# PSUM bank reassignment for the second graph layer: attention transposes, weighted sums and score terms, with the waits that guard them

A Trainium2 kernel in raw Bass, reviewed for correctness before it was run.

## The reference

~~~python
import numpy as np
import jax
import jax.numpy as jnp
def _softmax(x, axis=-1):
    return jax.nn.softmax(x, axis=axis)
def _gelu(x):
    return jax.nn.gelu(x, approximate=True)
def _silu(x):
    return jax.nn.silu(x)
def _sigmoid(x):
    return jax.nn.sigmoid(x)
def _layernorm(x, axis=-1, eps=1e-05):
    m = jnp.mean(x, axis=axis, keepdims=True)
    v = jnp.var(x, axis=axis, keepdims=True)
    return (x - m) / jnp.sqrt(v + eps)
def _scatter_add(tgt, idx, src, axis=0):
    return tgt.at[idx].add(src)
def _segment_sum(src, seg, n):
    return jax.ops.segment_sum(src, seg, n)
kernel_name = 'mk_adj_resnorm_d2_adj_r2_8b9ff2'
def setup_inputs(seed: int=0):
    np.random.seed(seed)
    _w = jnp.asarray
    def _rec_inputs():
        import jax
        import jax.numpy as jnp
        _gk = jax.random.key(seed)
        x = -0.0001538 + 1 * jax.random.normal(jax.random.fold_in(_gk, 1), (128, 64, 384), jnp.float32)
        _w = (1.0 + jnp.arange(64, dtype=jnp.float32)) ** (-0.5)
        _w = _w / _w.mean()
        _pij = jnp.clip(0.125 * _w[:, None] * _w[None, :], 0.0, 1.0)
        _a = jax.random.uniform(jax.random.fold_in(_gk, 2), (128, 64, 64)) < _pij
        _a = jnp.logical_or(_a, jnp.eye(64, dtype=bool))
        adj = _a
        return (x, adj)
    x, adj = _rec_inputs()
    def _L0_gnn_setup():
        import jax, jax.numpy as jnp
        import numpy as np
        B, S, H = (4, 1024, 384)
        NUM_HEADS = 6
        HEAD_SIZE = H // NUM_HEADS
        NEG = -9000000000000000.0
        def _heads(x):
            b, s, _ = x.shape
            return x.reshape(b, s, NUM_HEADS, HEAD_SIZE).transpose(0, 2, 1, 3)
        key = jax.random.key(seed)
        ks = jax.random.split(key, 10)
        seq_inputs = jax.random.normal(ks[0], (B, S, H), dtype=jnp.float32)
        gm = jax.random.randint(ks[1], (B, S, S), 0, 2) > 0
        graph_mask = gm | jnp.eye(S, dtype=bool)[None]
        sc = 1.0 / np.sqrt(H)
        Wq = jax.random.normal(ks[2], (H, H), dtype=jnp.float32) * sc
        bq = jnp.zeros((H,), dtype=jnp.float32)
        Wk = jax.random.normal(ks[3], (H, H), dtype=jnp.float32) * sc
        bk = jnp.zeros((H,), dtype=jnp.float32)
        Wv = jax.random.normal(ks[4], (H, H), dtype=jnp.float32) * sc
        bv = jnp.zeros((H,), dtype=jnp.float32)
        Wf = jax.random.normal(ks[5], (H, H), dtype=jnp.float32) * sc
        bf = jnp.zeros((H,), dtype=jnp.float32)
        return {'seq_inputs': seq_inputs, 'Wq': Wq, 'bq': bq, 'Wk': Wk, 'bk': bk, 'Wv': Wv, 'bv': bv, 'Wf': Wf, 'bf': bf, 'graph_mask': graph_mask}
    _L0_gnn_all = _L0_gnn_setup()
    _L0_gnn_in = {k: v for k, v in _L0_gnn_all.items() if k in ('Wq', 'bq', 'Wk', 'bk', 'Wv', 'bv', 'Wf', 'bf')}
    del _L0_gnn_all
    def _L1_gnn_setup():
        import jax, jax.numpy as jnp
        import numpy as np
        ATT_HEAD = 12
        IN_DIM = 384
        OUT_DIM = IN_DIM // ATT_HEAD
        LEAKY_ALPHA = 0.2
        B, N = (8, 256)
        key = jax.random.key(seed)
        ks = jax.random.split(key, 8)
        feat_in = jax.random.normal(ks[0], (B, N, IN_DIM), dtype=jnp.float32)
        adj = jax.random.randint(ks[1], (B, N, N), 0, 2) > 0
        lim_W = float(np.sqrt(6.0 / (IN_DIM + OUT_DIM)))
        W = jax.random.uniform(ks[2], (ATT_HEAD, IN_DIM, OUT_DIM), minval=-lim_W, maxval=lim_W, dtype=jnp.float32)
        b = jnp.zeros((OUT_DIM,), dtype=jnp.float32)
        lim_w = float(np.sqrt(6.0 / (OUT_DIM + 1)))
        w_src = jax.random.uniform(ks[3], (ATT_HEAD, OUT_DIM, 1), minval=-lim_w, maxval=lim_w, dtype=jnp.float32)
        w_dst = jax.random.uniform(ks[4], (ATT_HEAD, OUT_DIM, 1), minval=-lim_w, maxval=lim_w, dtype=jnp.float32)
        std_H = float(np.sqrt(2.0 / (IN_DIM + IN_DIM)))
        H_w = jax.random.normal(ks[5], (IN_DIM, IN_DIM), dtype=jnp.float32) * std_H
        H_b = jax.random.normal(ks[6], (IN_DIM,), dtype=jnp.float32) * 0.01
        return {'feat_in': feat_in, 'adj': adj, 'W': W, 'b': b, 'w_src': w_src, 'w_dst': w_dst, 'H_w': H_w, 'H_b': H_b}
    _L1_gnn_all = _L1_gnn_setup()
    _L1_gnn_in = {k: v for k, v in _L1_gnn_all.items() if k in ('W', 'b', 'w_src', 'w_dst', 'H_w', 'H_b')}
    del _L1_gnn_all
    return {'x': x, 'adj': adj, 'L0_gnn_Wq': _L0_gnn_in['Wq'], 'L0_gnn_bq': _L0_gnn_in['bq'], 'L0_gnn_Wk': _L0_gnn_in['Wk'], 'L0_gnn_bk': _L0_gnn_in['bk'], 'L0_gnn_Wv': _L0_gnn_in['Wv'], 'L0_gnn_bv': _L0_gnn_in['bv'], 'L0_gnn_Wf': _L0_gnn_in['Wf'], 'L0_gnn_bf': _L0_gnn_in['bf'], 'L1_gnn_W': _L1_gnn_in['W'], 'L1_gnn_b': _L1_gnn_in['b'], 'L1_gnn_w_src': _L1_gnn_in['w_src'], 'L1_gnn_w_dst': _L1_gnn_in['w_dst'], 'L1_gnn_H_w': _L1_gnn_in['H_w'], 'L1_gnn_H_b': _L1_gnn_in['H_b']}
def reference(x, adj, L0_gnn_Wq, L0_gnn_bq, L0_gnn_Wk, L0_gnn_bk, L0_gnn_Wv, L0_gnn_bv, L0_gnn_Wf, L0_gnn_bf, L1_gnn_W, L1_gnn_b, L1_gnn_w_src, L1_gnn_w_dst, L1_gnn_H_w, L1_gnn_H_b):
    import jax
    import jax.numpy as jnp
    def _L0_gnn_ref(seq_inputs, Wq, bq, Wk, bk, Wv, bv, Wf, bf, graph_mask):
        import jax, jax.numpy as jnp
        import numpy as np
        B, S, H = (4, 1024, 384)
        NUM_HEADS = 6
        HEAD_SIZE = H // NUM_HEADS
        NEG = -9000000000000000.0
        def _heads(x):
            b, s, _ = x.shape
            return x.reshape(b, s, NUM_HEADS, HEAD_SIZE).transpose(0, 2, 1, 3)
        q = _heads(seq_inputs @ Wq + bq)
        k = _heads(seq_inputs @ Wk + bk)
        v = _heads(seq_inputs @ Wv + bv)
        scores = jnp.einsum('bhqd,bhkd->bhqk', q, k) / np.sqrt(HEAD_SIZE)
        bias = jnp.where(graph_mask, 0.0, NEG)[:, None]
        probs = jax.nn.softmax(scores + bias, axis=-1)
        ctx = jnp.einsum('bhqk,bhkd->bhqd', probs, v)
        ctx = ctx.transpose(0, 2, 1, 3).reshape(seq_inputs.shape[0], seq_inputs.shape[1], H)
        return ctx @ Wf + bf
    def _L1_gnn_ref(feat_in, adj, W, b, w_src, w_dst, H_w, H_b):
        import jax, jax.numpy as jnp
        import numpy as np
        ATT_HEAD = 12
        IN_DIM = 384
        OUT_DIM = IN_DIM // ATT_HEAD
        LEAKY_ALPHA = 0.2
        B, N = (8, 256)
        h = jnp.einsum('bnd,ade->bane', feat_in, W)
        th = jnp.tanh(h)
        attn_src = jnp.einsum('bane,aeo->bano', th, w_src)
        attn_dst = jnp.einsum('bane,aeo->bano', th, w_dst)
        attn = attn_src + jnp.swapaxes(attn_dst, 2, 3)
        attn = jnp.where(attn >= 0, attn, LEAKY_ALPHA * attn)
        mask = ~adj[:, None, :, :]
        attn = jnp.where(mask, jnp.float32(-999.0), attn)
        attn = jax.nn.softmax(attn, axis=-1)
        feat_out = jnp.einsum('banm,bame->bane', attn, h) + b
        feat_out = jnp.swapaxes(feat_out, 1, 2).reshape(feat_in.shape[0], feat_in.shape[1], -1)
        feat_out = jax.nn.elu(feat_out)
        gate = jax.nn.sigmoid(feat_in @ H_w.T + H_b)
        return gate * feat_out + (1.0 - gate) * feat_in
    x = _layernorm(x + _L0_gnn_ref(x, L0_gnn_Wq, L0_gnn_bq, L0_gnn_Wk, L0_gnn_bk, L0_gnn_Wv, L0_gnn_bv, L0_gnn_Wf, L0_gnn_bf, adj), axis=-1)
    x = _layernorm(x + _L1_gnn_ref(x, adj, L1_gnn_W, L1_gnn_b, L1_gnn_w_src, L1_gnn_w_dst, L1_gnn_H_w, L1_gnn_H_b), axis=-1)
    return x
_drawn_inputs = setup_inputs
def setup_inputs(seed=0):
    import zlib
    import numpy as np
    out = dict(_drawn_inputs(seed))
    spreads = {'L0_gnn_bq': (0.0, 0.1),
     'L0_gnn_bk': (0.0, 2.0),
     'L0_gnn_bv': (0.0, 0.1),
     'L0_gnn_bf': (0.0, 0.1),
     'L1_gnn_b': (0.0, 0.1)}
    factors = {'L1_gnn_H_b': 33.995}
    for name, (base, spread) in spreads.items():
        noise = np.random.default_rng([zlib.crc32(name.encode()), seed]).standard_normal(out[name].shape)
        drawn = base * np.exp(spread * noise) if base else spread * noise
        out[name] = jnp.asarray(drawn.astype(out[name].dtype))
    for name, factor in factors.items():
        out[name] = (out[name] * factor).astype(out[name].dtype)
    return out
~~~

## The kernel before

This version passed the check below.

Parts that the change does not touch are left out, as marked.

~~~python
import numpy as np
import concourse.bass as bass
from concourse import mybir
from contextlib import ExitStack
def graph_attention_pair(nc, x_tok, x_feat, adj_nodes, wq, bq, wk, bk, wv, bv, wf, bf,
                         w1, b1, w_src, w_dst, hw_t, hb, out):
    F32, F32R, U8 = mybir.dt.float32, mybir.dt.float32r, mybir.dt.uint8
    ALU, ACT, AX = mybir.AluOpType, mybir.ActivationFunctionType, mybir.AxisListType
    P = 128
    TOKENS, D = x_tok.shape
    N = adj_nodes.shape[0]
    KT = D // P
    H0, DH0 = 6, 64
    H1, DH1 = 12, 32
    J0, J1 = H0 // 2, H1 // 2
    G = 2
    B = G * P // N
    C = G * P
    CHUNKS = TOKENS // C
    SCALE = float(DH0) ** -0.5
    NEG = 9000000000000000.0
    MASKED = -999.0
    ALPHA = 0.2
    EPS = 1e-5
    HEADS_PER_TILE = P // DH1
    LAST = 4
    CONSTS = 11
    BIAS_LOADS = 16 * (4 + P // DH1 + 1)
    BIAS0_READY = 7
    scratch = nc.dram_tensor("terms_scratch", (2, 2, J1, 2, C), F32).ap()
    ctx = ExitStack()
    with ctx:
        def sb(name, shape, dt=F32):
            return ctx.enter_context(nc.sbuf_tensor(name, shape, dt))
        def pb(name):
            return ctx.enter_context(nc.psum_tensor(name, [P, 512], F32))
        def sem(name):
            return ctx.enter_context(nc.semaphore(name))
        W = {n: (sb(n + "_hi", [P, KT, D], F32R), sb(n + "_lo", [P, KT, D], F32R))
# ... lines 40 to 121 left out
        s_t1, s_t1_sb, s_t1b_sb, s_pv1, s_neg, s_el, s_u1, s_u2, s_gated, s_z, s_zt = (
            sem(n) for n in ("s_t1", "s_t1_sb", "s_t1b_sb", "s_pv1", "s_neg", "s_el", "s_u1", "s_u2", "s_gated", "s_z", "s_zt"))
        s_bn2, s_mv2, s_ve2, s_rstd2, s_res = (sem(n) for n in ("s_bn2", "s_mv2", "s_ve2", "s_rstd2", "s_res"))
        s_out = [sem("s_out0"), sem("s_out1")]
        stage_0, stage_1, wf_full = (t[:, :, :].rearrange("p j t -> p (j t)")[:, 0:KT * D].rearrange("p (k n) -> p k n", n=D)
                                     for t in (*nbr, a1))
        stages = {"wq": stage_0, "wk": stage_1, "wv": stage_0, "wf": wf_full, "w1": stage_1, "hw": stage_0}
        ORDER = list(stages)
        w_rows = (bv_rep[:, :, :].rearrange("p k t -> p (k t)"), bf_rep[:, :])
        weighted = tuple(t[:, :, :].rearrange("p k t -> p (k t)").rearrange("p (g n) -> p g n", g=G) for t in (el, u))
        def head3(b):
            return b[:, 0:KT * P].rearrange("p (f t) -> p f t", t=P)
        def blocks(t):
# ... lines 135 to 138 left out
            return st0[i][:, what, :, :].rearrange("p g c -> p (g c)")
        def stat0(i, what):
            return stat0_out(i, what).unsqueeze(2).broadcast_to([P, G * 2 * J0, N])
        HALF1 = J1 * B // 2
        def a1_part(part):
            return blocks(a1)[:, part * HALF1:(part + 1) * HALF1, :]
        def stat1_out(what, part):
            return st1[:, what, part * HALF1:(part + 1) * HALF1]
        def stat1(what, part):
            return stat1_out(what, part).unsqueeze(2).broadcast_to([P, HALF1, N])
        def own_part(part):
            return own[:, part * HALF1:(part + 1) * HALF1].unsqueeze(2).broadcast_to([P, HALF1, N])
        def nbr_part(i, part):
            return blocks(nbr[i])[:, part * HALF1:(part + 1) * HALF1, :]
        def p1_blocks(g, halves):
            for heads, bk in ((slice(0, 8), bank[4 + 2 * g]), (slice(8, H1), bank[5 + 2 * g])):
                n = heads.stop - heads.start
                for b in halves:
                    r = slice(b * N, (b + 1) * N)
                    yield p1T[r, g, heads, r], bk[r, 0:n * N].rearrange("p (h q) -> p h q", q=N)
        def upto(T, k, per, n):
            return T * per + (n - k * per)
        def wait(eng, s, T, on, k, per, n):
            if on(k):
                eng.wait_ge(s, upto(T, k, per, n))
        def last(T, on, *uses):
            return [(s, upto(T, k, per, n)) for s, k, per, n in uses if on(k)][:1]
        def wait_last(eng, T, on, *uses):
            for s, v in last(T, on, *uses):
                eng.wait_ge(s, v)
        def wait_apart(eng, *waits):
            values = [(s, v if isinstance(v, int) else eng.compute_val(v)) for s, v in waits]
            eng.wait_ge(s_const, CONSTS)
            for s, v in values:
                eng.wait_ge(s, v)
        def dma_count(sems, T, par, on, k, times=1):
            c = (par + k) % 2
            return [(sems[c], T * (8 * times) + (16 * times - 8 * times * (k + c)))] if on(k) else []
        def wait_dma(eng, sems, T, par, on, k, times=1):
            for s, v in dma_count(sems, T, par, on, k, times):
# ... lines 179 to 194 left out
        def _(sp):
# ... lines 196 to 199 left out
            def load_biases():
                for col, b in ((bq_col, bq), (bk_col, bk), (bv_col, bv), (hb_col, hb)):
                    sp.dma_start(col[:, :], b.rearrange("(k p) -> p k", p=P), allow_slow_non_contiguous=True).then_inc(s_bias_load, 16)
                for q in range(HEADS_PER_TILE):
                    sp.dma_start(b1_col[q * DH1:(q + 1) * DH1, :], b1.rearrange("(e o) -> e o", o=1), allow_slow_non_contiguous=True).then_inc(s_bias_load, 16)
                sp.dma_start(bf_rep[:, :], bf.rearrange("(o n) -> o n", o=1).broadcast_to([P, D])).then_inc(s_bias_load, 16)
            def load_term_weights():
# ... lines 207 to 230 left out
            def exchange(T, par, on, k):
# ... lines 232 to 234 left out
                wait(sp, s_own_t, T, on, k + 2, 1, 1)
                wait(sp, s_terms_sb, T, on, k, 1, 1)
                sp.dma_start(scratch[i].rearrange("k j h t -> (k j h) t"), terms[0:2 * H1, :]).then_inc(s_scratch, 16)
                wait(sp, s_scratch, T, on, k, 16, 16)
                for half in range(2):
# ... lines 240 to 244 left out
            def step(T, par, on):
# ... lines 246 to 260 left out
                if on(4):
                    i, tok = par, offset(T, 4)
                    wait(sp, s_res, T, on, 4, 2, 2)
                    sp.dma_start(out[bass.ds(tok, C), :].rearrange("(g p) n -> p g n", p=P),
                                 res[i][:, :, :]).then_inc(s_out[i], 16)
# ... lines 266 to 281 left out
        def _(pool):
            pool.memset(ident[:, :], 0.0).then_inc(s_const, 1)
            pool.memset(ones[:, :], 1.0).then_inc(s_const, 1)
            pool.memset(masked_val[:, :], MASKED).then_inc(s_const, 1)
            pool.memset(score_terms[:, :, :], 0.0).then_inc(s_const, 1)
            pool.memset(power[:, :], -0.5).then_inc(s_const, 1)
            pool.memset(p0T[:, :, :, :], 0.0).then_inc(s_const, 1)
# ... lines 289 to 301 left out
            def inverse_std(T, on, k, s_moments, s_eps, s_done, n, eps):
                wait(pool, s_moments, T, on, k, 2, 2)
                pool.tensor_tensor(ve[n][:, :], mv[n][:, :, 1], eps, ALU.add).then_inc(s_eps, 1)
                wait(pool, s_eps, T, on, k, 1, 1)
                pool.tensor_tensor(rstd[n][:, :], ve[n][:, :], power[:, :], ALU.pow).then_inc(s_done, 1)
            def step(T, par, on):
                if on(3):
                    wait(pool, s_own, T, on, 3, 1, 1)
                    wait(pool, s_nbr, T, on, 3, 32, 32)
                    wait(pool, s_t1, T, on, 4, 2, 2)
                    pool.tensor_tensor(a1_part(1), nbr_part(1 - par, 1), own_part(1), ALU.add).then_inc(s_add1b, 1)
                if on(2):
                    wait(pool, s_x1t_sb, T, on, 2, 2, 2)
                    wait(pool, s_gate, T, on, 3, 3, 3)
                    pool.tensor_tensor(x1l[:, :, :], x1T[par][:, :, :], x1h[:, :, :].bitcast(F32), ALU.subtract).then_inc(s_x1l, 1)
# ... lines 317 to 322 left out
                if on(2):
# ... lines 324 to 326 left out
                    for kind in range(2):
                        wait(pool, (s_u1, s_z)[kind], T, on, 4, (2, 1)[kind], (2, 1)[kind])
                        wait(pool, s_reduced, T, on, 3, 2, kind + 1)
                        pool.tensor_tensor(weighted[kind], th[:, :, :], w_rows[kind].unsqueeze(1).broadcast_to([P, G, D]),
# ... lines 331 to 334 left out
                if on(4):
                    inverse_std(T, on, 4, s_mv2, s_ve2, s_rstd2, 1, eps_last[:, :])
                    wait(pool, s_rstd2, T, on, 4, 1, 1)
                    wait(pool, s_res, T, on, 5, 2, 2)
                    pool.tensor_tensor(ve[1][:, :], mv[1][:, :, 0], rstd[1][:, :], ALU.mult).then_inc(s_mean2, 1)
                    wait(pool, s_mean2, T, on, 4, 1, 1)
# ... lines 341 to 346 left out
                if on(0):
# ... lines 348 to 351 left out
                    pool.tensor_tensor(xb[par][:, :, :], xtok[par][:, :, :],
                                       bias0[:, :].unsqueeze(1).broadcast_to([P, G, D]), ALU.add).then_inc(s_xb, 1)
                    wait(pool, s_rec0, T, on, 0, 1, 1)
                    pool.tensor_tensor(s0_all(par), s0_all(par), stat0(par, 2), ALU.mult).then_inc(s_p0, 1)
# ... lines 356 to 358 left out
        def _(act):
            act.wait_ge(s_const, CONSTS)
            def high_half(n):
                act.wait_ge(s_wload[n], 16)
                act.activation(W[ORDER[n]][0][:, :, :], stages[ORDER[n]], ACT.Copy).then_inc(s_high, 1)
            act.activation(warm[:, :], ones[:, 0:1], ACT.Exp).then_inc(s_warm, 1)
            for n in range(2):
                high_half(n)
            def input_high(T, par, on, k):
                i = (par + k) % 2
                wait_dma(act, s_x_in, T, par, on, k)
                wait(act, s_v, T, on, k + 2, 2, 2)
                act.activation(xh[i][:, :, :], xt[i][:, :, :], ACT.Copy).then_inc(s_xh, 1)
            def exp1(T, on, part):
                wait(act, s_sub1, T, on, 3, 2, part + 1)
# ... lines 374 to 379 left out
                wait(act, s_gate, T, on, 2, 3, m + 1)
                wait(act, s_gated, T, on, 4, 1, 1)
                act.activation(gate[par][:, m, :], bank[1 - m % 2][:, 0:C], ACT.Tanh,
                               bias=hb_half[:, m:m + 1], scale=0.5).then_inc(s_gate_sb, 1)
            def probabilities_out(T, on, g):
                wait(act, s_t1, T, on, 3, 2, g + 1)
                wait(act, s_pv1, T, on, 4, 2, g + 1)
                for out_ap, in_ap in p1_blocks(g, (0, 1) if g == 0 else (0,)):
                    act.activation(out_ap, in_ap, ACT.Copy).then_inc((s_t1_sb, s_t1b_sb)[g], 1)
            def step(T, par, on):
                if on(4):
                    for g in range(G):
                        wait(act, s_pv1, T, on, 4, 2, g + 1)
                        wait(act, s_u1, T, on, 5, 2, 2)
                        wait(act, s_reduced, T, on, 3, 2, 1)
                        act.activation(el[:, :, g * P:(g + 1) * P], head3(bank[2 + g]), ACT.Relu,
                                       bias=b1_neg[:, :], scale=-1.0).then_inc(s_neg, 1)
                    wait(act, s_neg, T, on, 4, 2, 2)
                    act.activation(el[:, :, :], el[:, :, :], ACT.Exp, scale=-1.0).then_inc(s_el, 1)
                if on(0):
                    for m in range(KT):
                        wait(act, s_qk, T, on, 0, 3, m + 1)
                        wait(act, s_s0, T, on, 1, 2, 2)
                        b = bank[m % 2]
                        act.activation(qT[:, m, :], b[:, 0:C], ACT.Identity, bias=bq_col[:, m:m + 1]).then_inc(s_qk_sb, 1)
                        act.activation(kT[:, m, :], b[:, C:2 * C], ACT.Identity, bias=bk_col[:, m:m + 1]).then_inc(s_qk_sb, 1)
                    if not on(1):
                        for n in range(3, len(ORDER)):
                            high_half(n)
                if on(2):
                    for g in range(G):
                        wait(act, s_x1t, T, on, 2, 2, g + 1)
                        wait(act, s_gate, T, on, 3, 3, 3)
                        act.activation(x1h[:, :, g * P:(g + 1) * P], head3(bank[2 + g]), ACT.Copy).then_inc(s_x1h, 1)
                    for g in range(G):
                        wait(act, s_z, T, on, 4, 1, 1)
                        act.activation(x1T[par][:, :, g * P:(g + 1) * P], head3(bank[2 + g]), ACT.Copy).then_inc(s_x1t_sb, 1)
                if on(1):
                    for g in range(G):
                        wait(act, s_t0, T, on, 1, 2, g + 1)
                        wait(act, s_pv0, T, on, 2, 2, g + 1)
                        for b in range(2):
                            r = slice(b * N, (b + 1) * N)
                            act.activation(p0T[r, g, :, r], bank[2 + g][r, 0:J0 * P].rearrange("p (h q) -> p h q", q=N),
                                           ACT.Copy).then_inc(s_t0_sb, 1)
                if on(0):
                    for g in range(G):
                        wait(act, s_v, T, on, 0, 2, g + 1)
                        wait(act, s_pv0, T, on, 2, 2, g + 1)
                        act.activation(v[par][:, g, :], bank[1 - g][:, 0:D], ACT.Copy).then_inc(s_v_sb, 1)
                if on(3):
                    exp1(T, on, 0)
                if on(-1):
                    input_high(T, par, on, -1)
                if on(1):
                    for g in range(G):
                        wait(act, s_pv0, T, on, 1, 2, g + 1)
                        wait(act, s_wf, T, on, 2, 2, g + 1)
                        act.activation(ch[:, g, :, :], head3(bank[6 + g]), ACT.Copy).then_inc(s_ch, 1)
                if on(3):
                    exp1(T, on, 1)
                if on(2):
                    for g in range(G):
                        wait(act, s_h, T, on, 2, 2, g + 1)
                        wait(act, s_weighted, T, on, 3, 2, 2)
                        act.activation(th[:, g, :], bank[1 - g][:, 0:D], ACT.Tanh).then_inc(s_th, 1)
                        wait(act, s_pv1, T, on, 4, 2, g + 1)
                        act.activation(h[par][:, g, :], bank[1 - g][:, 0:D], ACT.Copy).then_inc(s_h_sb, 1)
                if on(2):
                    gate_out(T, par, on, 0)
                    gate_out(T, par, on, 1)
                    wait(act, s_terms, T, on, 2, 1, 1)
                    wait(act, s_scratch, T, on, 3, 16, 16)
                    act.activation(terms[:, :], bank[3][0:32, 0:C], ACT.Copy).then_inc(s_terms_sb, 1)
                if on(3):
                    probabilities_out(T, on, 0)
                if on(4):
                    wait(act, s_shift2, T, on, 4, 1, 1)
                    wait_dma(act, s_out, T, par, on, 6)
                    for g in range(G):
                        act.activation(res[par][:, g, :], bank[6 + g][:, 0:D], ACT.Identity,
                                       bias=shift[:, g:g + 1], scale=rstd[1][:, g:g + 1]).then_inc(s_res, 1)
                if on(2):
                    gate_out(T, par, on, 2)
                if on(3):
                    probabilities_out(T, on, 1)
                if on(0):
                    wait(act, s_sub0, T, on, 0, 1, 1)
                    act.activation(s0_all(par), s0_all(par), ACT.Exp).then_inc(s_exp0, 1)
            steps(act, step)
        @block.vector
        def _(dve):
# ... lines 472 to 480 left out
            def terms_of(T, on, kind):
                wait(dve, s_weighted, T, on, 2, 2, kind + 1)
                wait(dve, s_terms, T, on, 3, 1, 1)
                dve.tensor_reduce(score_terms[:, :, kind * H1:(kind + 1) * H1],
                                  weighted[kind].rearrange("p g (h e) -> p g h e", e=DH1), AX.X, ALU.add).then_inc(s_reduced, 1)
            def residual(T, par, on, g):
                wait(dve, s_wf, T, on, 1, 2, g + 1)
                wait(dve, s_xb, T, on, 1, 1, 1)
                wait(dve, s_x1, T, on, 2, 2, 2)
                dve.tensor_tensor(y[:, g, :], bank[1 - g][:, 0:D], xb[1 - par][:, g, :], ALU.add).then_inc(s_y, 1)
            def step(T, par, on):
                if on(4):
                    for g in range(G):
                        wait(dve, s_el, T, on, 4, 1, 1)
                        wait(dve, s_gated, T, on, 5, 1, 1)
                        wait(dve, s_z, T, on, 5, 1, 1)
                        wait(dve, s_reduced, T, on, 3, 2, 2)
                        dve.scalar_tensor_tensor(u[:, :, g * P:(g + 1) * P], el[:, :, g * P:(g + 1) * P], b1_neg1[:, :],
                                                 head3(bank[2 + g]), ALU.add, ALU.max).then_inc(s_u1, 1)
                    wait(dve, s_u1, T, on, 4, 2, 2)
                    dve.scalar_tensor_tensor(u[:, :, :], u[:, :, :], b1_col[:, :], x1T[par][:, :, :],
                                             ALU.add, ALU.subtract).then_inc(s_u2, 1)
                if on(3):
                    wait_dma(dve, s_adj1_in, T, par, on, 3, 2)
                    wait(dve, s_msk1, T, on, 4, 2, 2)
                    dve.tensor_scalar(no_edge[:, :], adj1[1 - par][:, :], 0.0, None, ALU.is_equal).then_inc(s_no_edge, 1)
                    wait(dve, s_own_t, T, on, 3, 1, 1)
                    wait(dve, s_add1b, T, on, 4, 1, 1)
                    dve.tensor_copy(own[:, :], bank[6][:, 0:J1 * B]).then_inc(s_own, 1)
                if on(4):
                    wait(dve, s_u2, T, on, 4, 1, 1)
                    wait(dve, s_gate_sb, T, on, 4, 3, 3)
                    dve.scalar_tensor_tensor(u[:, :, :], gate[par][:, :, :], 1.0, u[:, :, :],
                                             ALU.add, ALU.mult).then_inc(s_gated, 1)
                if on(3):
                    wait(dve, s_own, T, on, 3, 1, 1)
                    wait(dve, s_nbr, T, on, 3, 32, 32)
                    wait(dve, s_t1, T, on, 4, 2, 2)
                    dve.tensor_tensor(a1_part(0), nbr_part(1 - par, 0), own_part(0), ALU.add).then_inc(s_add1, 1)
                if on(4):
                    wait(dve, s_gated, T, on, 4, 1, 1)
                    wait(dve, s_zt, T, on, 5, 2, 2)
                    dve.scalar_tensor_tensor(z[:, :, :], x1T[par][:, :, :], 4.0, u[:, :, :],
                                             ALU.mult, ALU.add).then_inc(s_z, 1)
                if on(3):
                    for part in range(2):
                        wait(dve, (s_add1, s_add1b)[part], T, on, 3, 1, 1)
                        dve.scalar_tensor_tensor(a1_part(part), a1_part(part), ALPHA, a1_part(part),
                                                 ALU.mult, ALU.max).then_inc(s_lrelu, 1)
                        j = slice(part * J1 // 2, (part + 1) * J1 // 2)
                        wait_apart(dve, *last(T, on, (s_lrelu, 3, 2, part + 1)), *last(T, on, (s_no_edge, 3, 1, 1)))
                        dve.copy_predicated(a1[:, j, :], no_edge[:, :].unsqueeze(1).broadcast_to([P, J1 // 2, C]),
                                            masked_val[:, :].unsqueeze(2).broadcast_to([P, J1 // 2, C])).then_inc(s_msk1, 1)
                        wait(dve, s_msk1, T, on, 3, 2, part + 1)
                        dve.tensor_reduce(stat1_out(0, part), a1_part(part), AX.X, ALU.max).then_inc(s_max1, 1)
                if on(0):
                    for g in range(G):
# ... lines 538 to 540 left out
                        dve.scalar_tensor_tensor(s0[par][:, g, :].rearrange("p (j c) -> p j c", c=P), head3(bank[4 + g]), SCALE,
                                                 bias_m[par][:, g * P:(g + 1) * P].unsqueeze(1).broadcast_to([P, J0, P]),
                                                 ALU.mult, ALU.add).then_inc(s_s0_sb, 1)
                if on(3):
                    wait(dve, s_exp1, T, on, 3, 2, 1)
                    dve.tensor_reduce(stat1_out(1, 0), a1_part(0), AX.X, ALU.add).then_inc(s_sum1, 1)
                if on(1):
                    for g in range(G):
                        wait(dve, s_ch, T, on, 1, 2, g + 1)
                        wait(dve, s_wf, T, on, 2, 2, g + 1)
                        dve.tensor_tensor(cl[:, g, :, :], head3(bank[6 + g]), ch[:, g, :, :].bitcast(F32), ALU.subtract).then_inc(s_cl, 1)
                if on(0):
                    wait(dve, s_s0_sb, T, on, 0, 2, 2)
                    dve.tensor_reduce(stat0_out(par, 0), s0_all(par), AX.X, ALU.max).then_inc(s_max0, 1)
                if on(3):
                    wait(dve, s_exp1, T, on, 3, 2, 2)
                    dve.tensor_reduce(stat1_out(1, 1), a1_part(1), AX.X, ALU.add).then_inc(s_sum1, 1)
                    for part in range(2):
                        wait(dve, s_sum1, T, on, 3, 2, part + 1)
                        dve.reciprocal(stat1_out(2, part), stat1_out(1, part)).then_inc(s_rec1, 1)
                if on(4):
# ... lines 562 to 564 left out
                    for g in range(G):
                        wait_apart(dve, *last(T, on, (s_bn2, 4, 2, g + 1)), *last(T, on, (s_res, 5, 2, 2)))
                        dve.bn_aggr(mv[1][:, g, :], ln[1][:, g, :]).then_inc(s_mv2, 1)
                if on(1):
# ... lines 569 to 587 left out
                if on(3):
                    wait(dve, s_t1, T, on, 3, 2, 2)
                    wait(dve, s_pv1, T, on, 4, 2, 2)
                    for out_ap, in_ap in p1_blocks(1, (1,)):
                        dve.tensor_copy(out_ap, in_ap).then_inc(s_t1b_sb, 1)
                if on(1):
                    wait(dve, s_rstd, T, on, 1, 1, 1)
# ... lines 595 to 598 left out
                if on(0):
                    wait(dve, s_exp0, T, on, 0, 1, 1)
                    dve.tensor_reduce(stat0_out(par, 1), s0_all(par), AX.X, ALU.add).then_inc(s_sum0, 1)
                    wait(dve, s_sum0, T, on, 0, 1, 1)
                    dve.reciprocal(stat0_out(par, 2), stat0_out(par, 1)).then_inc(s_rec0, 1)
# ... lines 604 to 610 left out
            dve.tensor_scalar(b1_neg[:, :], b1_col[:, :], -1.0, None, ALU.mult).then_inc(s_prep, 1)
            dve.tensor_scalar(b1_neg1[:, :], b1_col[:, :], -1.0, -1.0, ALU.mult, ALU.add).then_inc(s_prep, 1)
            mask0(-1, 1, lambda k: k == -1, -1)
            for n in range(2, len(ORDER)):
                low_half(n)
            dve.wait_ge(s_prep_mm, 1)
            dve.tensor_tensor(bias0[:, :], bank[7][:, 0:D], bf_rep[:, :], ALU.add).then_inc(s_prep, 1)
            steps(dve, step)
        @block.tensor
        def _(pe):
            def product(out_ap, left, right):
                for k in range(KT):
# ... lines 623 to 625 left out
                    mm = pe.matmul(out_ap, ll, rh, start=False, stop=(k == KT - 1))
                return mm
            def weight(name, cols):
                return lambda k: tuple(w[:, k, cols] for w in W[name])
            def tokens(hi, lo, cols):
                return lambda k: (hi[:, k, cols], lo[:, k, cols])
            def bias_product():
                pe.wait_ge(s_prep, KT)
                pe.wait_ge(s_wload[ORDER.index("wf")], 16)
                for k in range(KT):
                    mm = pe.matmul(bank[7][:, 0:D], bv_rep[:, k, :], wf_full[:, k, :], start=(k == 0), stop=(k == KT - 1))
                mm.then_inc(s_prep_mm, 1)
            def step(T, par, on):
                prev = 1 - par
                for m in range(KT):
                    if on(0):
                        if not on(1):
                            pe.wait_ge(s_split, 2)
                        wait(pe, s_xl, T, on, 0, 1, 1)
                        if m == 0:
                            wait_last(pe, T, on, (s_gate_sb, 3, 3, 2), (s_y, 2, 2, 2), (s_v_sb, 1, 2, 2))
                        elif m == 1:
                            wait_last(pe, T, on, (s_gate_sb, 3, 3, 3), (s_y, 2, 2, 1), (s_v_sb, 1, 2, 1))
                        else:
                            wait(pe, s_qk_sb, T, on, 0, 6, 2)
                        fm = slice(m * P, (m + 1) * P)
                        b = bank[m % 2]
                        product(b[:, 0:C], weight("wq", fm), tokens(xh[par], xl[par], slice(0, C)))
                        product(b[:, C:2 * C], weight("wk", fm), tokens(xh[par], xl[par], slice(0, C))).then_inc(s_qk, 1)
                    if on(3) and m == 1:
                        wait(pe, s_own_row, T, on, 3, 32, 32)
                        wait(pe, s_t1b_sb, T, on, 4, 4, 4)
                        pe.matmul(bank[6][:, 0:J1 * B], own_row[prev][:, :], ident[0:J1 * B, 0:J1 * B],
                                  start=True, stop=True).then_inc(s_own_t, 1)
                if on(2):
                    for g in range(G):
                        wait(pe, s_x1, T, on, 2, 2, g + 1)
                        wait_last(pe, T, on, (s_u1, 4, 2, 2), (s_terms_sb, 3, 1, 1), (s_t0_sb, 2, 4, 2 * g + 2))
                        for f in range(KT):
                            mm = pe.transpose(bank[2 + g][:, f * P:(f + 1) * P], x1[:, g, f * P:(f + 1) * P], ident[:, :])
                        mm.then_inc(s_x1t, 1)
                for g in range(G):
                    if on(0):
                        if not on(1):
                            pe.wait_ge(s_split, 3)
                        if g == 0:
                            wait_last(pe, T, on, (s_t1_sb, 4, 4, 4), (s_s0_sb, 1, 2, 2))
                        wait(pe, s_qk_sb, T, on, 0, 6, 4 + 2 * g)
                        product(bank[1 - g][:, 0:D], tokens(xh[par], xl[par], slice(g * P, (g + 1) * P)),
                                weight("wv", slice(0, D))).then_inc(s_v, 1)
                    if on(1) and g == 0:
                        wait(pe, s_p0, T, on, 1, 1, 1)
                        for g0 in range(G):
                            wait(pe, s_x1t_sb, T, on, 2, 2, g0 + 1)
                            for j in range(J0):
                                mm = pe.transpose(bank[2 + g0][:, j * P:(j + 1) * P], s0[prev][:, g0, j * P:(j + 1) * P], ident[:, :])
                            mm.then_inc(s_t0, 1)
                if on(0):
                    for g in range(G):
                        for j in range(J0):
                            for b in range(2):
                                t = slice(g * P + b * N, g * P + (b + 1) * N)
                                for half in range(2):
                                    r = slice(half * DH0, (half + 1) * DH0)
                                    mm = pe.matmul(bank[4 + g][r, (2 * j + b) * N:(2 * j + b + 1) * N],
                                                   qT[r, j, t], kT[r, j, t], start=True, stop=True)
                        mm.then_inc(s_s0, 1)
                    if not on(1):
                        bias_product()
                if on(1):
                    wait(pe, s_v_sb, T, on, 1, 2, 2)
                    for g in range(G):
                        wait(pe, s_t0_sb, T, on, 1, 4, 2 * g + 2)
                        if g == 0:
                            wait_last(pe, T, on, (s_own, 3, 1, 1), (s_cl, 2, 2, 1))
                        else:
                            wait_last(pe, T, on, (s_t1b_sb, 4, 4, 4), (s_cl, 2, 2, 2))
                        for head in range(H0):
                            r, c = head % 2 * DH0, head * DH0
                            mm = pe.matmul(bank[6 + g][r:r + DH0, head // 2 * P:(head // 2 + 1) * P],
                                           v[prev][:, g, c:c + DH0], p0T[:, g, head, :], start=True, stop=True)
                        mm.then_inc(s_pv0, 1)
                if on(2):
                    if not on(3):
                        pe.wait_ge(s_split, len(ORDER))
                    wait(pe, s_x1l, T, on, 2, 1, 1)
                    for g in range(G):
                        wait_last(pe, T, on, (s_v_sb, 0, 2, g + 1), (s_gate_sb, 3, 3, 3 - g))
                        product(bank[1 - g][:, 0:D], tokens(x1h, x1l, slice(g * P, (g + 1) * P)),
                                weight("w1", slice(0, D))).then_inc(s_h, 1)
                if on(4):
                    wait(pe, s_z, T, on, 4, 1, 1)
                    for g in range(G):
                        wait_last(pe, T, on, (s_cl, 1, 2, g + 1), (s_own, 3, 1, 1), (s_t1b_sb, 4, 4, 4))
                        for f in range(KT):
                            mm = pe.transpose(bank[6 + g][:, f * P:(f + 1) * P], z[:, f, g * P:(g + 1) * P], ident[:, :])
                        mm.then_inc(s_zt, 1)
                if on(1):
                    if not on(2):
                        pe.wait_ge(s_split, 4)
                    for g in range(G):
                        wait(pe, s_cl, T, on, 1, 2, g + 1)
                        wait_last(pe, T, on, (s_h_sb, 2, 2, g + 1), (s_v_sb, 0, 2, g + 1))
                        product(bank[1 - g][:, 0:D], lambda j: (ch[:, g, j, :], cl[:, g, j, :]),
                                weight("wf", slice(0, D))).then_inc(s_wf, 1)
                for m in range(KT):
                    if on(2):
                        if m < 2:
                            wait_last(pe, T, on, (s_y, 1, 2, m + 1), (s_h_sb, 2, 2, m + 1))
                        else:
                            wait(pe, s_gate_sb, T, on, 2, 3, 1)
                        product(bank[1 - m % 2][:, 0:C], weight("hw", slice(m * P, (m + 1) * P)),
                                tokens(x1h, x1l, slice(0, C))).then_inc(s_gate, 1)
                    if on(2) and m == 1:
                        wait(pe, s_reduced, T, on, 2, 2, 2)
                        wait_last(pe, T, on, (s_t0_sb, 1, 4, 4), (s_x1t_sb, 2, 2, 2))
                        for g in range(G):
                            mm = pe.matmul(bank[3][0:32, g * P:(g + 1) * P], score_terms[:, g, :], ident[:, :], start=True, stop=True)
                        mm.then_inc(s_terms, 1)
                    if on(3) and m > 0:
                        g = m - 1
                        wait(pe, s_p1a, T, on, 3, 1, 1)
                        wait(pe, s_p1b, T, on, 3, 1, 1)
                        if g == 0:
                            wait_last(pe, T, on, (s_s0_sb, 0, 2, 2), (s_t1_sb, 4, 4, 4))
                        else:
                            wait_last(pe, T, on, (s_res, 4, 2, 2), (s_cl, 1, 2, 2), (s_own, 3, 1, 1))
                        for j in range(J1):
                            mm = pe.transpose(bank[4 + 2 * g + j // 4][:, j % 4 * P:(j % 4 + 1) * P],
                                              a1[:, j, g * P:(g + 1) * P], ident[:, :])
                        mm.then_inc(s_t1, 1)
                if on(3):
                    for g in range(G):
                        wait(pe, (s_t1_sb, s_t1b_sb)[g], T, on, 3, 4, 4)
                        if g == 0:
                            wait_last(pe, T, on, (s_t0_sb, 1, 4, 2), (s_x1t_sb, 2, 2, 1), (s_u1, 4, 2, 2))
                        else:
                            wait_last(pe, T, on, (s_terms_sb, 2, 1, 1), (s_u1, 4, 2, 2))
                        for head in range(H1):
                            r = head % HEADS_PER_TILE * DH1
                            mm = pe.matmul(bank[2 + g][r:r + DH1, head // HEADS_PER_TILE * P:(head // HEADS_PER_TILE + 1) * P],
                                           h[prev][:, g, head * DH1:(head + 1) * DH1], p1T[:, g, head, :], start=True, stop=True)
                        mm.then_inc(s_pv1, 1)
            pe.wait_ge(s_const, CONSTS)
            steps(pe, step)
INS = ("x_tok", "x_feat", "adj_nodes", "wq", "bq", "wk", "bk", "wv", "bv", "wf", "bf",
       "w1", "b1", "w_src", "w_dst", "hw_t", "hb")
def kernel(x, adj, L0_gnn_Wq, L0_gnn_bq, L0_gnn_Wk, L0_gnn_bk, L0_gnn_Wv, L0_gnn_bv, L0_gnn_Wf, L0_gnn_bf,
           L1_gnn_W, L1_gnn_b, L1_gnn_w_src, L1_gnn_w_dst, L1_gnn_H_w, L1_gnn_H_b):
    import concourse.bacc as bacc
    from concourse.bass_utils import run_bass_kernel_spmd
    graphs, nodes, dim = x.shape
    x_tok = np.ascontiguousarray(np.asarray(x).reshape(graphs * nodes, dim))
    edges = np.ascontiguousarray(np.asarray(adj).transpose(1, 0, 2)).reshape(nodes, graphs * nodes)
    arrays = dict(zip(INS, (
        x_tok, np.ascontiguousarray(x_tok.T), edges,
# ... lines 782 to 787 left out
    args = [nc.dram_tensor(n, a.shape, mybir.dt.from_np(a.dtype), kind="ExternalInput").ap() for n, a in arrays.items()]
    out = nc.dram_tensor("out", x_tok.shape, mybir.dt.float32, kind="ExternalOutput").ap()
# ... lines 790 to 793 left out
~~~

## The change

The change moves the second token group's layer-1 probability transposes from banks 6/7 to banks 2/3, and the layer-1 weighted sums from banks 2/3 to banks 6/7. The transposes then no longer wait for the final layernorm output `s_res` to leave banks 6/7, so they can start earlier. The score terms move to columns `C:2C` of bank 3, because the transposes use only columns `0:C` there. The tensor-engine waits are rewritten for the new owners of each bank.

~~~diff
--- before.py
+++ after.py
@@ -150,9 +150,9 @@
             return own[:, part * HALF1:(part + 1) * HALF1].unsqueeze(2).broadcast_to([P, HALF1, N])
         def nbr_part(i, part):
             return blocks(nbr[i])[:, part * HALF1:(part + 1) * HALF1, :]
         def p1_blocks(g, halves):
-            for heads, bk in ((slice(0, 8), bank[4 + 2 * g]), (slice(8, H1), bank[5 + 2 * g])):
+            for heads, bk in ((slice(0, 8), bank[4 - 2 * g]), (slice(8, H1), bank[5 - 2 * g])):
                 n = heads.stop - heads.start
                 for b in halves:
                     r = slice(b * N, (b + 1) * N)
                     yield p1T[r, g, heads, r], bk[r, 0:n * N].rearrange("p (h q) -> p h q", q=N)
@@ -391,9 +391,9 @@
                     for g in range(G):
                         wait(act, s_pv1, T, on, 4, 2, g + 1)
                         wait(act, s_u1, T, on, 5, 2, 2)
                         wait(act, s_reduced, T, on, 3, 2, 1)
-                        act.activation(el[:, :, g * P:(g + 1) * P], head3(bank[2 + g]), ACT.Relu,
+                        act.activation(el[:, :, g * P:(g + 1) * P], head3(bank[6 + g]), ACT.Relu,
                                        bias=b1_neg[:, :], scale=-1.0).then_inc(s_neg, 1)
                     wait(act, s_neg, T, on, 4, 2, 2)
                     act.activation(el[:, :, :], el[:, :, :], ACT.Exp, scale=-1.0).then_inc(s_el, 1)
                 if on(0):
@@ -449,9 +449,9 @@
                     gate_out(T, par, on, 0)
                     gate_out(T, par, on, 1)
                     wait(act, s_terms, T, on, 2, 1, 1)
                     wait(act, s_scratch, T, on, 3, 16, 16)
-                    act.activation(terms[:, :], bank[3][0:32, 0:C], ACT.Copy).then_inc(s_terms_sb, 1)
+                    act.activation(terms[:, :], bank[3][0:32, C:2 * C], ACT.Copy).then_inc(s_terms_sb, 1)
                 if on(3):
                     probabilities_out(T, on, 0)
                 if on(4):
                     wait(act, s_shift2, T, on, 4, 1, 1)
@@ -495,9 +495,9 @@
                         wait(dve, s_gated, T, on, 5, 1, 1)
                         wait(dve, s_z, T, on, 5, 1, 1)
                         wait(dve, s_reduced, T, on, 3, 2, 2)
                         dve.scalar_tensor_tensor(u[:, :, g * P:(g + 1) * P], el[:, :, g * P:(g + 1) * P], b1_neg1[:, :],
-                                                 head3(bank[2 + g]), ALU.add, ALU.max).then_inc(s_u1, 1)
+                                                 head3(bank[6 + g]), ALU.add, ALU.max).then_inc(s_u1, 1)
                     wait(dve, s_u1, T, on, 4, 2, 2)
                     dve.scalar_tensor_tensor(u[:, :, :], u[:, :, :], b1_col[:, :], x1T[par][:, :, :],
                                              ALU.add, ALU.subtract).then_inc(s_u2, 1)
                 if on(3):
@@ -653,15 +653,16 @@
                         product(b[:, 0:C], weight("wq", fm), tokens(xh[par], xl[par], slice(0, C)))
                         product(b[:, C:2 * C], weight("wk", fm), tokens(xh[par], xl[par], slice(0, C))).then_inc(s_qk, 1)
                     if on(3) and m == 1:
                         wait(pe, s_own_row, T, on, 3, 32, 32)
-                        wait(pe, s_t1b_sb, T, on, 4, 4, 4)
+                        wait(pe, s_u1, T, on, 4, 2, 1)
                         pe.matmul(bank[6][:, 0:J1 * B], own_row[prev][:, :], ident[0:J1 * B, 0:J1 * B],
                                   start=True, stop=True).then_inc(s_own_t, 1)
                 if on(2):
                     for g in range(G):
                         wait(pe, s_x1, T, on, 2, 2, g + 1)
-                        wait_last(pe, T, on, (s_u1, 4, 2, 2), (s_terms_sb, 3, 1, 1), (s_t0_sb, 2, 4, 2 * g + 2))
+                        wait(pe, s_terms_sb, T, on, 3, 1, 1)
+                        wait_last(pe, T, on, (s_t1b_sb, 4, 4, 4), (s_t0_sb, 2, 4, 2 * g + 2))
                         for f in range(KT):
                             mm = pe.transpose(bank[2 + g][:, f * P:(f + 1) * P], x1[:, g, f * P:(f + 1) * P], ident[:, :])
                         mm.then_inc(s_x1t, 1)
                 for g in range(G):
@@ -698,9 +699,9 @@
                         wait(pe, s_t0_sb, T, on, 1, 4, 2 * g + 2)
                         if g == 0:
                             wait_last(pe, T, on, (s_own, 3, 1, 1), (s_cl, 2, 2, 1))
                         else:
-                            wait_last(pe, T, on, (s_t1b_sb, 4, 4, 4), (s_cl, 2, 2, 2))
+                            wait_last(pe, T, on, (s_u1, 4, 2, 2), (s_cl, 2, 2, 2))
                         for head in range(H0):
                             r, c = head % 2 * DH0, head * DH0
                             mm = pe.matmul(bank[6 + g][r:r + DH0, head // 2 * P:(head // 2 + 1) * P],
                                            v[prev][:, g, c:c + DH0], p0T[:, g, head, :], start=True, stop=True)
@@ -715,9 +716,9 @@
                                 weight("w1", slice(0, D))).then_inc(s_h, 1)
                 if on(4):
                     wait(pe, s_z, T, on, 4, 1, 1)
                     for g in range(G):
-                        wait_last(pe, T, on, (s_cl, 1, 2, g + 1), (s_own, 3, 1, 1), (s_t1b_sb, 4, 4, 4))
+                        wait_last(pe, T, on, (s_cl, 1, 2, g + 1), (s_own, 3, 1, 1))
                         for f in range(KT):
                             mm = pe.transpose(bank[6 + g][:, f * P:(f + 1) * P], z[:, f, g * P:(g + 1) * P], ident[:, :])
                         mm.then_inc(s_zt, 1)
                 if on(1):
@@ -739,32 +740,29 @@
                     if on(2) and m == 1:
                         wait(pe, s_reduced, T, on, 2, 2, 2)
                         wait_last(pe, T, on, (s_t0_sb, 1, 4, 4), (s_x1t_sb, 2, 2, 2))
                         for g in range(G):
-                            mm = pe.matmul(bank[3][0:32, g * P:(g + 1) * P], score_terms[:, g, :], ident[:, :], start=True, stop=True)
+                            mm = pe.matmul(bank[3][0:32, C + g * P:C + (g + 1) * P], score_terms[:, g, :], ident[:, :], start=True, stop=True)
                         mm.then_inc(s_terms, 1)
                     if on(3) and m > 0:
                         g = m - 1
                         wait(pe, s_p1a, T, on, 3, 1, 1)
                         wait(pe, s_p1b, T, on, 3, 1, 1)
                         if g == 0:
                             wait_last(pe, T, on, (s_s0_sb, 0, 2, 2), (s_t1_sb, 4, 4, 4))
                         else:
-                            wait_last(pe, T, on, (s_res, 4, 2, 2), (s_cl, 1, 2, 2), (s_own, 3, 1, 1))
+                            wait_last(pe, T, on, (s_t0_sb, 1, 4, 4), (s_x1t_sb, 2, 2, 2), (s_t1b_sb, 4, 4, 4))
                         for j in range(J1):
-                            mm = pe.transpose(bank[4 + 2 * g + j // 4][:, j % 4 * P:(j % 4 + 1) * P],
+                            mm = pe.transpose(bank[4 - 2 * g + j // 4][:, j % 4 * P:(j % 4 + 1) * P],
                                               a1[:, j, g * P:(g + 1) * P], ident[:, :])
                         mm.then_inc(s_t1, 1)
                 if on(3):
                     for g in range(G):
                         wait(pe, (s_t1_sb, s_t1b_sb)[g], T, on, 3, 4, 4)
-                        if g == 0:
-                            wait_last(pe, T, on, (s_t0_sb, 1, 4, 2), (s_x1t_sb, 2, 2, 1), (s_u1, 4, 2, 2))
-                        else:
-                            wait_last(pe, T, on, (s_terms_sb, 2, 1, 1), (s_u1, 4, 2, 2))
+                        wait_last(pe, T, on, (s_res, 4, 2, g + 1), (s_cl, 1, 2, g + 1))
                         for head in range(H1):
                             r = head % HEADS_PER_TILE * DH1
-                            mm = pe.matmul(bank[2 + g][r:r + DH1, head // HEADS_PER_TILE * P:(head // HEADS_PER_TILE + 1) * P],
+                            mm = pe.matmul(bank[6 + g][r:r + DH1, head // HEADS_PER_TILE * P:(head // HEADS_PER_TILE + 1) * P],
                                            h[prev][:, g, head * DH1:(head + 1) * DH1], p1T[:, g, head, :], start=True, stop=True)
                         mm.then_inc(s_pv1, 1)
             pe.wait_ge(s_const, CONSTS)
             steps(pe, step)
~~~

## The check

The check is the build for the chip, then a run in the instruction-level simulator with its race detector on. The run must end, and the outputs must be finite and agree with the reference within bounds. The ways it can end:

A. it passes
B. a data race: two accesses to the same memory (SBUF, PSUM or DRAM) that nothing orders, a PSUM bank conflict among them
C. a semaphore race: a wait that different increments can meet, or an increment or clear that is not ordered with a wait and can change what the wait sees
D. deadlock or hang: instructions wait on each other for ever, whether the build finds the cycle, the simulator stops, or the run times out
E. NaN or inf turns up in an output or on the way
F. wrong values: finite, but they differ from the reference by more than the check allows
G. a read of memory that was never written or still holds another tile's data, or an access out of bounds
H. the build refuses the kernel: no space, an operand or instruction that the hardware rules do not allow, or a check of the builder such as low-precision accumulation
I. the chip stops the program with an error

## The review, before the run

Constants: P=128, N=64, C=256, J1=6, KT=3, 32 chunks. `upto` gives `(T-k)*per+n`, so `wait(.., k, per, n)` names increment n of chunk T-k.

**Addresses.** With g=1, `bank[4 - 2 * g + j // 4]` gives bank 2 for j=0..3 (512 columns) and bank 3 for j=4,5 (columns 0:256). `p1_blocks` reads bank 2 for eight heads and bank 3 for four, 512 and 256 columns, which matches. Writer (`bank[6 + g]` in pv1) and readers (Relu and `s_u1`) agree. Terms are written and read at `C:2C`.

**Banks 6/7.**
- own_t into bank 6 waits for `s_u1` number 1 of chunk T-4. That follows `s_el`, so both the ACT and DVE reads of bank 6 are over. At T=3 it has no wait, but PE already waited for `s_cl` before wf in the previous step.
- pv0 g=0 waits for `s_own`. pv0 g=1 waits for `s_u1` number 2, or `s_cl` during fill.
- zt waits for `s_z`, which follows `s_gated`, `s_u2` and `s_u1`. Dropping `s_t1b_sb` there is therefore safe.
- pv1 waits for `s_res` g+1. That follows `s_shift2` and so both layernorm statistics reads. At T=3 it takes `s_cl` instead.

**Banks 2/3 across steps.** x1t waits for `s_terms_sb` of chunk T-3, needed because its columns 0:384 overlap the terms at 256:384. It also waits for `s_t1b_sb` of chunk T-4, or `s_t0_sb` during fill. t0 follows x1t through `s_x1t_sb`.

**Counts.** `s_t1b_sb` still gets two increments from ACT and two from DVE per chunk. `s_t1_sb` gets four. The partial waits on `s_u1` and `s_res` each count one engine's in-order increments.

**Deadlock.** The early `s_u1` wait needs DVE's first work of step T. That needs `s_el`, which needs pv1 of step T-1, so it depends on nothing later in PE's step T. Moving the `s_res` wait from the transposes to pv1 only relaxes PE.

**Numerics and written bits.** No accumulation group spans the moved writes. A start flag clears bits, not data, and the q/k pair in one bank already relies on that.

**Least trusted place: bank 3 within one step.** At m == 1 PE writes terms to `bank[3][0:32, C + g * P:...]` and raises `s_terms`. ACT then reads them with `act.activation(terms[:, :], bank[3][0:32, C:2 * C], ACT.Copy)`. At m == 2 PE transposes j=4,5 into bank 3, columns 0:256, on all 128 partitions.

At `m == 2`, the waits before that write are:
- `s_gate_sb` number 1, which is `gate_out(.., 0)`. ACT issues it before `gate_out(.., 1)` and the terms copy.
- `s_p1a` and `s_p1b` of chunk T-3. These cannot depend on ACT work from `probabilities_out(.., 0)` onward, which itself waits for the transposes they release. Nothing shown makes them depend on the terms copy.
- `(s_t0_sb, 1, 4, 4)`, an ACT increment issued earlier in the step.

None of these follows `s_terms_sb` of the current step. The old code held that wait, `(s_terms_sb, 2, 1, 1)`, in front of the only write that followed terms into bank 3. It is gone from there, and the new wait covers only the previous step's terms.

The columns are disjoint, so no value is overwritten. But a PE write and an ACT read share bank 3, partitions 0-31, with nothing ordering them. The Trainium skill's PSUM page says such a pair collides even at different columns, and that guarding must go by bank and 32-partition quadrant. It happens on every step with both `on(2)` and `on(3)`, first at T=3.

The ACT/DVE split of `p1_blocks(1, ..)` is different, since partitions 0-63 and 64-127 are separate quadrants. In the code shown, the old version has no unordered pair in one bank and quadrant, so its pass does not show that the detector ignores disjoint columns. If the detector compares bytes only, this version passes.

A 0.29, B 0.61, C 0.02, D 0.03, E 0.01, F 0.02, G 0.01, H 0.005, I 0.005.

Forecast: B

## The result

The version failed with a data race.

~~~text
PsumBankConflict: PSUM bank conflict (core 0): PE WRITE(bank3) and the earlier Activation READ(bank3) both use PSUM bank 3, partitions 0-31, and nothing orders them: the earlier instruction is Activation instruction #90 and engine PE is only synchronized with Activation instructions through #88. Two engines may not access one 2048-byte PSUM bank within the same 32-partition quadrant at the same time, reads included and whether or not their bytes overlap (here partitions 0-31 on Activation and 0-127 on PE): the bank is one single-ported RAM per partition and the hardware does not arbitrate. On trn2 the NEFF runs to completion and NRT reports TRAINIUM_NC_ERROR_TYPE_PSUM_COLLISION (NRT_EXEC_COMPLETED_WITH_ERR, code 1004), a colliding read can return corrupted data and a colliding Activation or DVE write is mostly dropped; measured for every pairing of a PE write, an Activation read or write and a DVE read or write in one block, clean across quadrants and across banks. Order the two with a semaphore wait, or put them on different banks. (neuron-cc's scheduler fences such pairs, in a pass concourse does not run; Tile serializes the accesses to each PSUM bank.)
Prior Instruction I-1058 : ACT Activation wait:S[s_scratch]>=16 out=[dt.float32@terms_set:[[256, 32], [1, 256]]] in=[dt.float32@bank3_set+256:[[512, 32], [1, 256]], 0, 1, 0] func=ActivationFunctionType.Copy  update:S[s_terms_sb]++1
Current Instruction I-3962 :  PE Matmult out=[dt.float32@bank3_set:[[512, 128], [1, 128]]] in=[dt.float32@ident_set:[[128, 128], [1, 128]], dt.float32@a1_set+1152:[[1536, 128], [1, 128]]] start_tensor_calc=True stop_tensor_calc=True is_transpose=True tile_size=(128, 128) tile_position=(0, 0) 
~~~

## The repair

A later version passed the same check. Against the failing version:

~~~diff
--- before.py
+++ after.py
@@ -744,19 +744,19 @@
                             mm = pe.matmul(bank[3][0:32, C + g * P:C + (g + 1) * P], score_terms[:, g, :], ident[:, :], start=True, stop=True)
                         mm.then_inc(s_terms, 1)
                     if on(3) and m > 0:
                         g = m - 1
                         wait(pe, s_p1a, T, on, 3, 1, 1)
                         wait(pe, s_p1b, T, on, 3, 1, 1)
                         if g == 0:
                             wait_last(pe, T, on, (s_s0_sb, 0, 2, 2), (s_t1_sb, 4, 4, 4))
                         else:
-                            wait_last(pe, T, on, (s_t0_sb, 1, 4, 4), (s_x1t_sb, 2, 2, 2), (s_t1b_sb, 4, 4, 4))
+                            wait_last(pe, T, on, (s_terms_sb, 2, 1, 1), (s_t1b_sb, 4, 4, 4))
                         for j in range(J1):
                             mm = pe.transpose(bank[4 - 2 * g + j // 4][:, j % 4 * P:(j % 4 + 1) * P],
                                               a1[:, j, g * P:(g + 1) * P], ident[:, :])
                         mm.then_inc(s_t1, 1)
                 if on(3):
                     for g in range(G):
                         wait(pe, (s_t1_sb, s_t1b_sb)[g], T, on, 3, 4, 4)
                         wait_last(pe, T, on, (s_res, 4, 2, g + 1), (s_cl, 1, 2, g + 1))
                         for head in range(H1):
~~~

## Why

**The two accesses.** At `m == 1` PE writes the score terms with `pe.matmul(bank[3][0:32, C + g * P:C + (g + 1) * P], ...)` and raises `s_terms`. ACT then reads them with `act.activation(terms[:, :], bank[3][0:32, C:2 * C], ACT.Copy).then_inc(s_terms_sb, 1)`. At `m == 2`, where g is 1, PE transposes into `bank[4 - 2 * g + j // 4]`, which is bank 2 for j = 0..3 and bank 3 for j = 4, 5.

The message names this pair. The ACT instruction reads `bank3_set+256` over 32 partitions and updates `s_terms_sb`. The PE instruction is a transpose whose input is `a1_set+1152`. One partition's row of `a1` is J1 * C = 1536 elements, and 1152 = 4 * 256 + 128, so it is j = 4, g = 1, the first of these transposes to enter bank 3.

**The trip.** The ACT instruction waits for `s_scratch` >= 16. From `wait(act, s_scratch, T, on, 3, 16, 16)`, `upto` gives 16 * T + 16 - 48, which equals 16 at T = 3. That is the first step with both `on(2)` and `on(3)`.

**Why nothing orders them.** ACT issues `gate_out(T, par, on, 0)`, then `gate_out(T, par, on, 1)`, then the terms copy. The latest of these that PE waits for before the transposes is the first, through `wait(pe, s_gate_sb, T, on, 2, 3, 1)`.

The transposes' own wait list starts with `(s_t0_sb, 1, 4, 4)`. `wait_last` keeps only the first entry that is on, so at T = 3 it waits for the probability copies, which ACT issued earlier still. The tool says that PE is synchronized through Activation #88 and that the read is #90. A distance of two fits the first gate and the terms copy.

In the version before, the g = 1 transposes went to banks 6/7. The write into bank 3 that followed the terms in a step was the weighted sum, guarded by `(s_terms_sb, 2, 1, 1)`. The change sent the weighted sum to bank 7 and deleted that guard, while the transposes took over bank 3. The new `wait(pe, s_terms_sb, T, on, 3, 1, 1)` covers only the preceding chunk's copy.

**The column move.** Shifting the terms to `C:2C` keeps the bytes apart, but the rule goes by bank and 32-partition quadrant. The message says "whether or not their bytes overlap".

**The repair.** One line changes: the g = 1 list becomes `(s_terms_sb, 2, 1, 1), (s_t1b_sb, 4, 4, 4)`. PE now waits for the increment attached to the conflicting read itself, so this cures the fault rather than silencing the check.

The two entries it drops are not lost. In a step with `on(2)`, ACT issues the copies behind `s_x1t_sb` and `s_t0_sb` before the terms copy, on the same in-order queue. In drain steps, where `on(2)` is off, there is no terms copy, and the list falls through to `s_t1b_sb` as it did before. The wait makes no cycle, as the pass shows: the terms copy itself waits for `s_terms`, raised earlier in PE's order, and the previous chunk's `s_scratch`.

The moves of the weighted sums to banks 6/7, the `s_u1` and `s_res` waits and the changed `p1_blocks` were left as they were and passed.

**Not settled.** With the wait restored, the column move may no longer be needed (not run). How much speed the wait gives back is not shown either.

## On a chip

It can do harm on a chip: the Trainium skill's PSUM page reports that a TensorE write overlapping a ScalarE read in one bank and quadrant, at disjoint columns too, raises `PSUM_COLLISION` with status 1004, and that colliding reads mostly return wrong data. Corrupted `terms` would go through `scratch` into the attention scores. Whether the two instructions would really overlap in time was not measured for this kernel.

## The review in hindsight

The review was right about the pair, the step and the class. What decided it was listing waits in front of the `m == 2` transposes and placing the ACT work that each can depend on against the terms copy in ACT's program order: "None of these follows `s_terms_sb` of the current step." It also found which old guard had been deleted, and that is the entry that the repair puts back.

It then applied the bank-and-quadrant rule instead of accepting that disjoint columns make the two accesses independent.

One piece of reasoning is weak, though harmless. For the transposes of `x1` it says the `s_terms_sb` wait is "needed because its columns 0:384 overlap the terms at 256:384". By the rule that it uses later, the two accesses to bank 3 must be ordered even if no column overlapped.

The 0.29 left on a pass rested on the detector possibly comparing only bytes, which the code shown could not decide.

## What to carry to other kernels

When buffers swap PSUM banks, take each bank anew and list its accesses in each engine's program order; a guard belongs to the bank, so check that whichever instruction of another engine now touches that bank next, reads included, is ordered behind the earlier access. Disjoint columns do not separate two engines: look for a different bank, a different 32-partition quadrant, or a semaphore wait on an increment that fires once the earlier access has completed. With a helper that keeps only the first applicable wait, check that this one increment comes at or after every access it must cover, and that it belongs to the right chunk.
